# Re-partition of the 25 node blocks into the seven groups that pipeline the propagation and GRU rounds

A Trainium2 kernel in raw Bass, reviewed for correctness before it was run.

## The reference

~~~python
import numpy as np
import jax
import jax.numpy as jnp
def _softmax(x, axis=-1):
    return jax.nn.softmax(x, axis=axis)
def _gelu(x):
    return jax.nn.gelu(x, approximate=True)
def _silu(x):
    return jax.nn.silu(x)
def _sigmoid(x):
    return jax.nn.sigmoid(x)
def _layernorm(x, axis=-1, eps=1e-05):
    m = jnp.mean(x, axis=axis, keepdims=True)
    v = jnp.var(x, axis=axis, keepdims=True)
    return (x - m) / jnp.sqrt(v + eps)
def _scatter_add(tgt, idx, src, axis=0):
    return tgt.at[idx].add(src)
def _segment_sum(src, seg, n):
    return jax.ops.segment_sum(src, seg, n)
kernel_name = 'mk_gnn_preln_d2_gnn_r32_5c0507'
def setup_inputs(seed: int=0):
    np.random.seed(seed)
    _w = jnp.asarray
    def _rec_inputs():
        import jax
        import jax.numpy as jnp
        _gk = jax.random.key(seed)
        x = -0.000202 + 1 * jax.random.normal(jax.random.fold_in(_gk, 1), (3125, 64), jnp.float32)
        _s = jax.random.randint(jax.random.fold_in(_gk, 2), (50000,), 0, 3125, jnp.int32)
        _d = jax.random.randint(jax.random.fold_in(_gk, 3), (50000,), 0, 3125, jnp.int32)
        _loop = jnp.arange(3125, dtype=jnp.int32)
        src = jnp.concatenate([_s, _d, _loop])
        dst = jnp.concatenate([_d, _s, _loop])
        _o = jnp.argsort(dst, stable=True)
        src = src[_o]
        dst = dst[_o]
        edge_weight1 = -0.000414295 + 0.999828 * jax.random.normal(jax.random.fold_in(_gk, 13), (103125, 1), jnp.float32)
        return (x, src, dst, edge_weight1)
    x, src, dst, edge_weight1 = _rec_inputs()
    def _L0_gnn_setup():
        import jax, jax.numpy as jnp
        import numpy as np
        N_NODES = 3125
        N_EDGES = 50000
        IN_FEAT = 64
        OUT_FEAT = 64
        key = jax.random.key(seed)
        k1, k2, k3, k4, k5 = jax.random.split(key, 5)
        x = jax.random.normal(k1, (N_NODES, IN_FEAT), dtype=jnp.float32)
        row = jax.random.randint(k2, (N_EDGES,), 0, N_NODES, dtype=jnp.int32)
        col = jax.random.randint(k3, (N_EDGES,), 0, N_NODES, dtype=jnp.int32)
        col = jnp.where(col == row, (col + 1) % N_NODES, col)
        edge_index = jnp.stack([row, col], axis=0)
        W = jax.random.normal(k4, (2, IN_FEAT, OUT_FEAT), dtype=jnp.float32) * 0.05
        b = jax.random.normal(k5, (OUT_FEAT,), dtype=jnp.float32) * 0.05
        return {'x': x, 'edge_index': edge_index, 'W': W, 'b': b}
    _L0_gnn_all = _L0_gnn_setup()
    _L0_gnn_in = {k: v for k, v in _L0_gnn_all.items() if k in ('W', 'b')}
    del _L0_gnn_all
    def _L1_gnn_setup():
        import jax, jax.numpy as jnp
        import numpy as np
        N = 3125
        E = 50000
        H = 64
        T = 2
        def gru_cell(x, h, W_ih_t, W_hh_t, b_ih_t, b_hh_t):
            gi = x @ W_ih_t.T + b_ih_t
            gh = h @ W_hh_t.T + b_hh_t
            ir, iz, inn = jnp.split(gi, 3, axis=1)
            hr, hz, hn = jnp.split(gh, 3, axis=1)
            r = jax.nn.sigmoid(ir + hr)
            z = jax.nn.sigmoid(iz + hz)
            n = jnp.tanh(inn + r * hn)
            return (1.0 - z) * n + z * h
        key = jax.random.key(seed)
        ks = jax.random.split(key, 12)
        hv = jax.random.normal(ks[0], (N, H), dtype=jnp.float32)
        he = jax.random.normal(ks[1], (E, 1), dtype=jnp.float32)
        src = jax.random.randint(ks[2], (E,), 0, N, dtype=jnp.int32)
        dst = jax.random.randint(ks[3], (E,), 0, N, dtype=jnp.int32)
        s_msg = 1.0 / np.sqrt(2 * H + 1)
        W_msg = jax.random.uniform(ks[4], (T, 2 * H, 2 * H + 1), jnp.float32, -s_msg, s_msg)
        b_msg = jax.random.uniform(ks[5], (T, 2 * H), jnp.float32, -s_msg, s_msg)
        s_gru = 1.0 / np.sqrt(H)
        W_ih = jax.random.uniform(ks[6], (T, 3 * H, 2 * H), jnp.float32, -s_gru, s_gru)
        W_hh = jax.random.uniform(ks[7], (T, 3 * H, H), jnp.float32, -s_gru, s_gru)
        b_ih = jax.random.uniform(ks[8], (T, 3 * H), jnp.float32, -s_gru, s_gru)
        b_hh = jax.random.uniform(ks[9], (T, 3 * H), jnp.float32, -s_gru, s_gru)
        return {'hv': hv, 'he': he, 'src': src, 'dst': dst, 'W_msg': W_msg, 'b_msg': b_msg, 'W_ih': W_ih, 'W_hh': W_hh, 'b_ih': b_ih, 'b_hh': b_hh}
    _L1_gnn_all = _L1_gnn_setup()
    _L1_gnn_in = {k: v for k, v in _L1_gnn_all.items() if k in ('W_msg', 'b_msg', 'W_ih', 'W_hh', 'b_ih', 'b_hh')}
    del _L1_gnn_all
    return {'x': x, 'src': src, 'dst': dst, 'edge_weight1': edge_weight1, 'L0_gnn_W': _L0_gnn_in['W'], 'L0_gnn_b': _L0_gnn_in['b'], 'L1_gnn_W_msg': _L1_gnn_in['W_msg'], 'L1_gnn_b_msg': _L1_gnn_in['b_msg'], 'L1_gnn_W_ih': _L1_gnn_in['W_ih'], 'L1_gnn_W_hh': _L1_gnn_in['W_hh'], 'L1_gnn_b_ih': _L1_gnn_in['b_ih'], 'L1_gnn_b_hh': _L1_gnn_in['b_hh']}
def reference(x, src, dst, edge_weight1, L0_gnn_W, L0_gnn_b, L1_gnn_W_msg, L1_gnn_b_msg, L1_gnn_W_ih, L1_gnn_W_hh, L1_gnn_b_ih, L1_gnn_b_hh):
    import jax
    import jax.numpy as jnp
    def _L0_gnn_ref(x, edge_index, W, b):
        import jax, jax.numpy as jnp
        import numpy as np
        N_NODES = 3125
        N_EDGES = 50000
        IN_FEAT = 64
        OUT_FEAT = 64
        row, col = (edge_index[0], edge_index[1])
        ones = jnp.ones((edge_index.shape[1],), dtype=x.dtype)
        deg = jax.ops.segment_sum(ones, row, num_segments=N_NODES)
        dis = jnp.where(deg > 0, jax.lax.rsqrt(jnp.maximum(deg, 1.0)), 0.0)
        w = -(dis[row] * dis[col])
        def prop(h):
            return jax.ops.segment_sum(w[:, None] * h[row], col, num_segments=N_NODES)
        tx0 = x
        tx1 = prop(x)
        out = tx0 @ W[0] + tx1 @ W[1] + b
        return jax.nn.relu(out)
    def _L1_gnn_ref(hv, he, src, dst, W_msg, b_msg, W_ih, W_hh, b_ih, b_hh):
        import jax, jax.numpy as jnp
        import numpy as np
        N = 3125
        E = 50000
        H = 64
        T = 2
        def gru_cell(x, h, W_ih_t, W_hh_t, b_ih_t, b_hh_t):
            gi = x @ W_ih_t.T + b_ih_t
            gh = h @ W_hh_t.T + b_hh_t
            ir, iz, inn = jnp.split(gi, 3, axis=1)
            hr, hz, hn = jnp.split(gh, 3, axis=1)
            r = jax.nn.sigmoid(ir + hr)
            z = jax.nn.sigmoid(iz + hz)
            n = jnp.tanh(inn + r * hn)
            return (1.0 - z) * n + z * h
        n_nodes = hv.shape[0]
        n_rounds = W_msg.shape[0]
        for t in range(n_rounds):
            feat = jnp.concatenate([hv[dst], hv[src], he], axis=1)
            act = feat @ W_msg[t].T + b_msg[t]
            a = jax.ops.segment_sum(act, dst, num_segments=n_nodes)
            hv = gru_cell(a, hv, W_ih[t], W_hh[t], b_ih[t], b_hh[t])
        return hv
    edge_index = jnp.stack([src, dst])
    h = jnp.maximum(_layernorm(x, axis=-1), 0.0)
    x = x + _L0_gnn_ref(h, edge_index, L0_gnn_W, L0_gnn_b)
    h = jnp.maximum(_layernorm(x, axis=-1), 0.0)
    x = x + _L1_gnn_ref(h, edge_weight1, src, dst, L1_gnn_W_msg, L1_gnn_b_msg, L1_gnn_W_ih, L1_gnn_W_hh, L1_gnn_b_ih, L1_gnn_b_hh)
    return x
_drawn_inputs = setup_inputs
def setup_inputs(seed=0):
    import zlib
    import numpy as np
    out = dict(_drawn_inputs(seed))
    spreads = {}
    factors = {'L1_gnn_b_hh': 2.81}
    for name, (base, spread) in spreads.items():
        noise = np.random.default_rng([zlib.crc32(name.encode()), seed]).standard_normal(out[name].shape)
        drawn = base * np.exp(spread * noise) if base else spread * noise
        out[name] = jnp.asarray(drawn.astype(out[name].dtype))
    for name, factor in factors.items():
        out[name] = (out[name] * factor).astype(out[name].dtype)
    return out
~~~

## The kernel before

This version passed the check below.

Parts that the change does not touch are left out, as marked.

~~~python
import numpy as np
import concourse.bass as bass
import concourse.mybir as mybir
from concourse.alu_op_type import AluOpType as ALU
F32, BF16, FP16, I32 = mybir.dt.float32, mybir.dt.bfloat16, mybir.dt.float16, mybir.dt.int32
U32 = mybir.dt.uint32
ACT = mybir.ActivationFunctionType
AX = mybir.AxisListType
N, F, E = 3125, 64, 103125
P, NB = 125, 25
EROWS, EP = 125, 825
D = 13
SLOTS = 4
WCAP = 128 * SLOTS
KEYS = D * NB
KPAD = KEYS + 1
NPAIR = -(-N // (2 * D))
PAIRS = 8
TURNS = NPAIR // PAIRS
NW = 2 * NPAIR
RING = 4
DC = NW * D
NWT = 256
COUNT_MAX = 256
MAGIC = 1.5 * 2 ** 23
EPS = 1e-5
GROUPS = [range(0, 4), range(4, 8), range(8, 12), range(12, 16), range(16, 19), range(19, 22), range(22, 25)]
G, NG = 4, len(GROUPS)
PARTS = 3 * F
SLOT = 256
XW = F + 4
GATES = 4 * F
REC = 4
ACC = F + 2
PH_WORDS = 9010
def build_program(nc, x, src, dst, ew, w0, b0, wmsg, bmsg, wih, whh, bih, bhh, out):
    from contextlib import ExitStack
    ctx = ExitStack()
    sb = lambda name, shape, dt: ctx.enter_context(nc.sbuf_tensor(name, shape, dt))
    sem = lambda name: ctx.enter_context(nc.semaphore(name))
    recs = nc.dram_tensor("edge_records", (E * REC,), F32).ap()
    weight_sums = nc.dram_tensor("weight_sums", (3, DC * NB), F32).ap()
    feat_rows = nc.dram_tensor("feature_rows", (N, F), F32).ap()
    with ctx:
        counts = sb("counts", [128, NB, DC], BF16)
        xs = sb("xs", [P, NB, F], F32)
        state = sb("state", [P, NB, XW], F32)
        ident = sb("ident", [128, 128], F32)
        identb = sb("identb", [128, 128], BF16)
        w01 = sb("w01", [128, F], F32)
        bias0 = sb("bias0", [P, F], F32)
        wc1 = sb("wc1", [128, 2, 3 * F], F32)
        wc2 = sb("wc2", [XW, 2, GATES], F32)
        dis = sb("dis", [P, NB], F32)
        ndis = sb("ndis", [P, NB], F32)
        small = sb("small", [128, 64], F32)
        starts = sb("starts", [1, NWT], I32)
        flag_i = sb("flag_i", [1, 1], I32)
        phase = sb("phase", [128, PH_WORDS], F32)
        ps = ctx.enter_context(nc.psum_tensor("ps", [128, 8, 512], F32))
        class Carve:
            def __init__(self, flat, size):
                self.flat, self.at, self.size = flat, 0, size
            def __call__(self, words, parts=128, dt=F32):
                v = self.flat[0:parts, self.at:self.at + words]
                self.at += words
                assert self.at <= self.size, (self.at, self.size)
                return v if dt == F32 else v.bitcast(dt)
        flat = counts[:, :, :].rearrange("p a b -> p (a b)").bitcast(F32)
        e = Carve(flat, NB * DC // 2)
        dstx = e(EP + COUNT_MAX, dt=I32)
        srci = e(EP, dt=I32)
        wgt = e(EP)
        rec = e(EP * REC)
        key_b, key_q, tmp_a, tmp_b = e(EP), e(EP), e(EP), e(EP)
        he_r = e(EP)
        rows_i = e(2 * EP, dt=I32).rearrange("p (g n) -> p g n", g=2)
        junk = e(2 * EP).rearrange("p (g n) -> p g n", g=2)
        wih_n = e(4 * 128, parts=96).rearrange("p (t g k) -> p t g k", t=2, g=2)
        whh_n = e(4 * F, parts=96).rearrange("p (t g k) -> p t g k", t=2, g=2)
        wmsg_n = e(2 * 130).rearrange("p (t k) -> p t k", t=2)
        wihT = e(2 * 3 * F).rearrange("p (t k) -> p t k", t=2)
        ln_b = e(NB * F, parts=P).rearrange("p (b f) -> p b f", f=F)
        rec3 = rec.rearrange("p (n r) -> p n r", r=REC)
        rec16 = rec.bitcast(BF16).rearrange("p (n r) -> p n r", r=2 * REC)
        g_ = Carve(flat, NB * DC // 2)
        iota_n = g_(N, parts=P)
        hot_n = g_(N, parts=P)
        acc = g_(NB * ACC, parts=P).rearrange("p (b f) -> p b f", f=ACC)
        g_idx = g_(2, parts=P, dt=I32)
        g_idf, g_wgt = g_(1, parts=P), g_(1, parts=P)
        g_msg = g_(ACC, parts=P)
        g_rows = g_(NB * F, parts=P).rearrange("p (b f) -> p b f", f=F)
        b_ = Carve(phase[:, :], PH_WORDS)
        iota_k = b_(2 * KPAD * SLOTS // 2, dt=FP16).rearrange("p (w k j) -> p w k j", w=2, j=SLOTS)
        iota_s = b_(128 * SLOTS // 2, dt=FP16).rearrange("p (k j) -> p k j", j=SLOTS)
        record = b_(PAIRS * 2 * SLOTS * REC).rearrange("p (q w j r) -> p q w j r", q=PAIRS, w=2, r=REC)
        record16 = record.rearrange("p q w j r -> p (q w j r)").bitcast(BF16).rearrange(
            "p (q w j r) -> p q w j r", q=PAIRS, w=2, r=2 * REC)
        key_row = b_(RING * 2 * SLOTS, dt=FP16).rearrange("p (q r m) -> p q r m", q=RING, r=2)
        hot_s = b_(2 * 2 * SLOTS * 64, dt=BF16).rearrange("p (h w k j) -> p h w k j", h=2, w=2, j=SLOTS)
        hot_k = b_(2 * 2 * SLOTS * KPAD // 2, dt=BF16).rearrange("p (h w k j) -> p h w k j", h=2, w=2, j=SLOTS)
        herows = b_(RING * 2 * KEYS).rearrange("p (q w k) -> p q w k", q=RING, w=2)
        pair_off = b_(2 * NPAIR).rearrange("p (r n) -> p r n", r=2)
        zeros = b_((KEYS + 1) // 2 + 1, dt=BF16)
        r_ = Carve(phase[:, :], PH_WORDS)
        parts = [r_((NB * (PARTS + 1) + 1) // 2, dt=BF16)[:, 0:NB * (PARTS + 1)].rearrange(
            "p (b f) -> p b f", f=PARTS + 1) for _ in range(2)]
        x1 = [r_(G * 2 * F, parts=P).rearrange("p (b f) -> p b f", f=2 * F) for _ in range(2)]
        x2 = [r_(G * XW, parts=P).rearrange("p (b f) -> p b f", f=XW) for _ in range(2)]
        scaled = parts[1].rearrange("p b f -> p (b f)")[0:P, 0:2 * NB * F].bitcast(F32).rearrange("p (b f) -> p b f", f=F)
        wsums = phase[0:P, r_.at:r_.at + 3 * NB * NB].rearrange("p (k b c) -> p k b c", k=3, b=NB)
        assert 3 * NB * NB <= 4 * 2 * P + G * 4 * F
        xT = r_(4 * 2 * P).rearrange("p (b c n) -> p b c n", b=4, c=2)
        rz = r_(G * 2 * F, parts=P).rearrange("p (b f) -> p b f", f=2 * F)
        nn = r_(G * 2 * F, parts=P).rearrange("p (b f) -> p b f", f=2 * F)
        ua = r_(G * F, parts=P).rearrange("p (b f) -> p b f", f=F)
        ub = r_(G * F, parts=P).rearrange("p (b f) -> p b f", f=F)
        stat = r_(4 * G, parts=P).rearrange("p (k b) -> p k b", k=4)
        thr, cnt, rowi, rp = small[:, 0:2], small[:, 2:4], small[:, 4:6], small[:, 6:8]
        rowi_i, rowi_u = small[:, 8:10].bitcast(I32), small[:, 8:10].bitcast(U32)
        viol, dst0, ones_c = small[0:P, 18:20], small[0:P, 11:12], small[:, 12:13]
        flag_f, span = small[0:1, 14:15], small[0:1, 15:16]
        cnt2 = small[:, 16:18]
        rp_row = e(2 * NWT, parts=1)
        lns = sb("lns", [P, 4, NB], F32)
        ps_win = [ps[:, 2 * q:2 * q + 2, :] for q in range(2)]
        ps_deg, ps_misc = ps[:, 4, :], ps[:, 5, :]
        ps_wt = [ps[:, 6, :], ps[:, 7, :]]
        ps_sum = [ps[:, 2 * k:2 * k + 2, :].rearrange("p a (c f) -> p (a c) f", f=SLOT) for k in range(2)]
        ps_T = [ps[:, 4 + k, :].rearrange("p (s n) -> p s n", s=4) for k in range(2)]
        ps_G = [ps[:, 6 + k, 0:GATES] for k in range(2)]
        tails_set = sem("tails_set")
        dst_in, src_in, wgt_in, x_in = sem("dst_in"), sem("src_in"), sem("wgt_in"), sem("x_in")
        weights_in = sem("weights_in")
        ids_made, tables_made = sem("ids_made"), sem("tables_made")
        dve = sem("dve_done")
        pool = sem("pool_done")
        actc = sem("act_done")
        pec = sem("pe_done")
        rowidx_ready, rows_in = sem("rowidx_ready"), [sem("rows_in0"), sem("rows_in1")]
        keys_made = sem("keys_made")
        weights_rounded = sem("weights_rounded")
        viol_made = sem("viol_made")
        products_out = sem("products_out")
        centred, squared = sem("centred"), sem("squared")
        records_out = sem("records_out")
        starts_ready = sem("starts_ready")
        record_in = [sem(f"record_in{q}") for q in range(PAIRS)]
        keys_ready = sem("keys_ready")
        weights_ready = sem("weights_ready")
        hots_ready = sem("hots_ready")
        pair_summed = sem("pair_summed")
        pair_out = sem("pair_out")
        wsum_out = [sem(f"wsum_out{h}") for h in range(2)]
        wsum_in = sem("wsum_in")
        scaled_ready = sem("scaled_ready")
        features_ready = sem("features_ready")
        rounded = sem("rounded")
        counted = sem("counted")
        state_ready = sem("state_ready")
        sums_ready = sem("sums_ready")
        x1_state, x1_ready = sem("x1_state"), sem("x1_ready")
        trans_done = sem("trans_done")
        trans_out = sem("trans_out")
        gates_done = sem("gates_done")
        gates_out = sem("gates_out")
        tanh_in, tanh_out = sem("tanh_in"), sem("tanh_out")
        var_in, std_out = sem("var_in"), sem("std_out")
        result_ready, stored = sem("result_ready"), sem("stored")
        g_tables, g_rows_out, g_in, g_gathered = sem("g_tables"), sem("g_rows_out"), sem("g_in"), sem("g_gathered")
        g_weighed = sem("g_weighed")
        g_hot, g_summed, g_added, g_feats = sem("g_hot"), sem("g_summed"), sem("g_added"), sem("g_feats")
        def chain_of(eng, s):
            count = [0]
            def link(ins, wait=True):
                count[0] += 1
                ins.then_inc(s, 1)
                if wait:
                    eng.wait_ge(s, count[0])
                return count[0]
            link.count = count
            return link
        dst_rows = dst.rearrange("(r n) -> r n", n=EP)
        src_rows = src.rearrange("(r n) -> r n", n=EP)
        wgt_rows = ew.rearrange("(r n) o -> r (n o)", n=EP)
        out_v = out.rearrange("(b p) f -> p b f", p=P)
        N_WEIGHTS = 2 + 2 * 7
        def out_count(t, k):
            if isinstance(k, int) and k < 0:
                return out_count(t - 1, k + NB)
            return k + 1 if t == 0 else NB + 2 * NB * (t - 1) + 2 * (k + 1)
        def blocks(g):
            return slice(GROUPS[g][0], GROUPS[g][-1] + 1)
        def wsum_stores(h):
            return 16 * (NPAIR // RING + (NPAIR % RING > 2 * h))
        def products(g):
            return (nn, rz)[g % 2]
        chunks = [slice(0, 5), slice(5, 14), slice(14, NB)]
        SPLIT_ORDER = [(0, 0), (0, 1), (1, 0), (0, 2), (2, 0), (1, 1), (1, 2), (2, 1), (2, 2)]
        round_order = [s for s in SPLIT_ORDER if s[0] < 2]
        at = {}
        block = ctx.enter_context(nc.Block())
        @block.vector
        def _(v):
            link = chain_of(v, dve)
            tt, ts, stt = nc.vector.tensor_tensor, nc.vector.tensor_scalar, nc.vector.scalar_tensor_tensor
            red = nc.vector.tensor_reduce
            nc.vector.memset(dstx[96:128, EP:], 1 << 20).then_inc(tails_set, 1)
            nc.vector.memset(zeros, 0.0).then_inc(tails_set, 1)
            nc.vector.memset(wc2[:, :, :], 0.0).then_inc(tails_set, 1)
            nc.vector.memset(rec16[0:P, :, 7], 0.0).then_inc(tails_set, 1)
            nc.vector.memset(ones_c, 1.0).then_inc(tails_set, 1)
            link(nc.vector.memset(state[:, :, F + 2:], 1.0))
            v.wait_ge(dst_in, 48)
            link(nc.vector.tensor_copy(dst0, dstx[0:P, 0:1]))
            at["dst0"] = link.count[0]
            v.wait_ge(pec, 1)
            v.wait_ge(tables_made, 1)
            for g in range(2):
                link(ts(junk[:, g, 0:P], ps_misc[:, 0:P], thr[:, g:g + 1], 0.0, ALU.is_lt, ALU.add,
                        accum_out=cnt[:, g:g + 1]))
            link(ts(rowi, cnt, -1.0, 0.0, ALU.add, ALU.max))
            nc.vector.tensor_copy(rowi_i, rowi).then_inc(rowidx_ready, 1)
            v.wait_ge(src_in, 16)
            link(ts(key_q[0:P], srci[0:P], 1.0 / P, -0.5 + 0.5 / P, ALU.mult, ALU.add))
            link(ts(key_b[0:P], key_q[0:P], MAGIC, -MAGIC, ALU.add, ALU.add))
# ... lines 228 to 315 left out
            def sums_to_x1(t, g, fast):
                gb, n, K = blocks(g), len(GROUPS[g]), t * NG + g
                x = x1[K % 2][:, 0:n, F:]
                v.wait_ge(x1_state, K + 1)
# ... lines 320 to 337 left out
            def finish_first(g):
                gb, n = blocks(g), len(GROUPS[g])
                v.wait_ge(gates_out, out_count(0, GROUPS[g][-1]))
                bias = bias0[:, :].unsqueeze(1).broadcast_to([P, n, F])
                a, b, st = ua[:, 0:n], ub[:, 0:n], stat[:, :, 0:n]
# ... lines 343 to 353 left out
            def finish_gru(t, g):
                gb, n = blocks(g), len(GROUPS[g])
                v.wait_ge(gates_out, out_count(t, GROUPS[g][-1]))
                a, b = ua[:, 0:n], ub[:, 0:n]
                link(tt(a, rz[:, 0:n, 0:F], nn[:, 0:n, F:], ALU.mult))
# ... lines 359 to 363 left out
            def rounds(t, fast):
# ... lines 365 to 367 left out
                for g in range(NG + 1):
# ... lines 369 to 377 left out
                    elif fast:
                        link(i)
                        i = write_parts((t + 1) % 2, gb, state[:, gb, 0:F], ua[:, 0:len(GROUPS[g - 1])])
                    else:
                        link(i)
# ... lines 383 to 426 left out
        def _(g):
# ... lines 428 to 449 left out
            def x1_state_half(t, n):
                gb, size, K = blocks(n), len(GROUPS[n]), t * NG + n
                if t > 0:
                    g.wait_ge(state_ready, (t - 1) * NG + n + 1)
                if K >= 2:
                    g.wait_ge(trans_done, NB * ((K - 2) // NG) + GROUPS[(K - 2) % NG][-1] + 1)
                if t == 0:
                    gp.tensor_copy(x1[K % 2][:, 0:size, 0:F], state[:, gb, 0:F]).then_inc(x1_state, 1)
# ... lines 458 to 515 left out
        def _(a):
# ... lines 517 to 534 left out
            def transposes_out(t, k):
                K = t * NB + k
# ... lines 537 to 542 left out
            def gates_to_sbuf(t, g, k):
                n, K = k - GROUPS[g][0], t * NB + k
                a.wait_ge(gates_done, K + 1)
                if n == 0 and t * NG + g > 0:
# ... lines 547 to 558 left out
            def group_function(t, g):
                n = len(GROUPS[g])
                if t == 0:
                    a.wait_ge(var_in, g + 1)
# ... lines 563 to 566 left out
            def rounds(fast):
# ... lines 568 to 575 left out
                for t in range(3):
                    for g in range(NG):
                        for n, k in enumerate(GROUPS[g]):
                            transposes_out(t, k)
                            if t == 0 and g > 0 and n == 1:
# ... lines 581 to 615 left out
        def _(pe):
# ... lines 617 to 645 left out
            def transpose_block(t, k):
                g = [k in blocks_of for blocks_of in GROUPS].index(True)
                n, K = k - GROUPS[g][0], t * NG + g
                if n == 0:
                    pe.wait_ge(x1_ready, K + 1)
# ... lines 651 to 656 left out
            def gates_block(t, k):
                pe.wait_ge(trans_out, out_count(t, k))
                after_block(gates_out, t, k - 2)
                K = t * NB + k
# ... lines 661 to 671 left out
            def sums(t, g, k, sources):
                n, width = k - GROUPS[g][0], PARTS + 1 if t == 0 else PARTS
                for s in sources:
                    last = mm(ps_sum[(t * NG + g) % 2][:, n, 0:width], counts[0:P, s, k * P:k * P + 128],
                              parts[t % 2][0:P, s, 0:width], start=(s == 0 and n % 2 == 0), stop=(s == NB - 1),
                              skip_group_check=True)
                if k == GROUPS[g][-1] and sources[-1] == NB - 1:
                    last.then_inc(sums_ready, 1)
            def first_group(t):
                if t == 0:
                    for c, gb in enumerate(chunks):
                        pe.wait_ge(features_ready, c + 1)
                        for k in GROUPS[0]:
                            sums(0, 0, k, range(gb.start, gb.stop))
                    return
                pe.wait_ge(x1_ready, t * NG - 1)
                late = range(NG - 3, NG)
                pe.wait_ge(state_ready, t * NG - len(late))
                tail = GROUPS[NG - 1]
                for n, k in enumerate(GROUPS[0]):
                    sums(t, 0, k, range(0, GROUPS[late[0]][0]))
                    if n < len(tail):
                        step(t - 1, tail[n])
                    if n == len(tail):
                        gates_block(t - 1, NB - 1)
                for g in late:
                    pe.wait_ge(state_ready, (t - 1) * NG + g + 1)
                    for k in GROUPS[0]:
                        sums(t, 0, k, GROUPS[g])
            def other_group(t, g):
                if t * NG + g >= 2:
                    pe.wait_ge(x1_ready, t * NG + g - 1)
                before = GROUPS[g - 1]
                for n, k in enumerate(GROUPS[g]):
                    sums(t, g, k, range(NB))
                    if n < len(before):
                        step(t, before[n])
                for k in before[len(GROUPS[g]):]:
                    step(t, k)
            with pe.If(general == 0):
# ... lines 712 to 744 left out
                for t in range(3):
                    first_group(t)
                    for g in range(1, NG):
                        other_group(t, g)
                for k in GROUPS[NG - 1]:
                    step(2, k)
                gates_block(2, NB - 1)
# ... lines 752 to 770 left out
        def _(sp):
# ... lines 772 to 801 left out
            with sp.If(general == 0):
# ... lines 803 to 812 left out
                AHEAD = PAIRS - 1
# ... lines 814 to 849 left out
_INS = ["x", "src", "dst", "edge_weight1", "L0_gnn_W", "L0_gnn_b", "L1_gnn_W_msg", "L1_gnn_b_msg",
        "L1_gnn_W_ih", "L1_gnn_W_hh", "L1_gnn_b_ih", "L1_gnn_b_hh"]
def kernel(**inputs):
# ... lines 853 to 856 left out
    for name in _INS:
        a = np.ascontiguousarray(inputs[name])
        arrays[f"in_{name}"] = a
        args.append(nc.dram_tensor(f"in_{name}", a.shape, mybir.dt.from_np(a.dtype), kind="ExternalInput").ap())
    out = nc.dram_tensor("out", (N, F), F32, kind="ExternalOutput").ap()
# ... lines 862 to 864 left out
~~~

## The change

The change redraws the seven groups of node blocks from sizes 4,4,4,4,3,3,3 to 3,4,4,4,4,4,2. A shorter last group leaves less transpose, gate and finish work at the seam between two rounds. A first group of three still has one more block than the last group, so the remaining steps of the old round interleave with the first sums of the new one. All buffers keep their size, because no group exceeds `G = 4`.

~~~diff
--- before.py
+++ after.py
@@ -23,9 +23,9 @@
 NWT = 256
 COUNT_MAX = 256
 MAGIC = 1.5 * 2 ** 23
 EPS = 1e-5
-GROUPS = [range(0, 4), range(4, 8), range(8, 12), range(12, 16), range(16, 19), range(19, 22), range(22, 25)]
+GROUPS = [range(0, 3), range(3, 7), range(7, 11), range(11, 15), range(15, 19), range(19, 23), range(23, 25)]
 G, NG = 4, len(GROUPS)
 PARTS = 3 * F
 SLOT = 256
 XW = F + 4
~~~

## The check

The check is the build for the chip, then a run in the instruction-level simulator with its race detector on. The run must end, and the outputs must be finite and agree with the reference within bounds. The ways it can end:

A. it passes
B. a data race: two accesses to the same memory (SBUF, PSUM or DRAM) that nothing orders, a PSUM bank conflict among them
C. a semaphore race: a wait that different increments can meet, or an increment or clear that is not ordered with a wait and can change what the wait sees
D. deadlock or hang: instructions wait on each other for ever, whether the build finds the cycle, the simulator stops, or the run times out
E. NaN or inf turns up in an output or on the way
F. wrong values: finite, but they differ from the reference by more than the check allows
G. a read of memory that was never written or still holds another tile's data, or an access out of bounds
H. the build refuses the kernel: no space, an operand or instruction that the hardware rules do not allow, or a check of the builder such as low-precision accumulation
I. the chip stops the program with an error

## The review, before the run

Coverage first. The ranges are 0-2, 3-6, 7-10, 11-14, 15-18, 19-22 and 23-24. Every block from 0 to 24 appears once and in order. `NG` stays 7, so the parities `K % 2`, `(t * NG + g) % 2` and `products(g)` are unchanged.

**Seam between rounds (most dangerous).** In `first_group(t)`, `tail` is now 23,24 and `GROUPS[0]` is 0,1,2.
- The loop runs `step(t - 1, 23)` at n=0 and `step(t - 1, 24)` at n=1. At n=2, `if n == len(tail)` issues `gates_block(t - 1, NB - 1)`.
- That last call needs `len(GROUPS[0]) > len(tail)`. It was 4 > 3 and is now 3 > 2. Without it, `state_ready` for group 6 would never arrive and PE would hang.
- The early sources are `range(0, GROUPS[late[0]][0])`, which is 0..14. The wait `state_ready >= t * NG - 3` covers groups 0..3, also exactly 0..14.
- The late sources are 15-18, 19-22 and 23-24, each behind its own wait. The final source is 24, so `sources[-1] == NB - 1` still fires `sums_ready` once, on block 2.

**Unequal neighbours in `other_group`.** Group 1 has four blocks after a group of three; `if n < len(before)` skips the fourth step. Group 6 has two blocks after four; `before[len(GROUPS[g]):]` issues steps 21 and 22 afterwards. All 25 steps per round are issued in ascending order.

**Cyclic waits.** Group 3 of the old round must finish before PE enters the seam. Its last gate, block 14, is issued with step 15 in `other_group(t, 5)`. Group 4 ends at 18, whose gate goes out with step 19. Group 5 ends at 22, whose gate goes out with step 23 inside the seam, before its late wait. No wait precedes the work that satisfies it on the same queue.

**ACT hook.** `if t == 0 and g > 0 and n == 1` needs two blocks in every group after the first. The last group has exactly two, so n=1 is reached at block 24. A hidden hook at n == 2 would now be skipped for group 6. It is unlikely in rounds 1 and 2, because `rz` and `nn` are shared there. The previous group's function has to be issued before the next group's first gate evacuation, which falls at about n=1 if ACT trails by one block as PE does.

**PSUM sums.** Each `ps_sum` half holds four 256-word slots in two banks. `start=(s == 0 and n % 2 == 0)` clears a bank at slots 0 and 2. The odd slot then overwrites because its written bits are clear, as the Trainium skill's PSUM page describes. Groups of 2, 3 and 4 all obey this. Reuse waits for `x1_ready` of the group two earlier, in `other_group` and in `first_group` (`t * NG - 1`).

**x1 reuse.** Pool waits `trans_done` for `GROUPS[(K - 2) % NG][-1] + 1`, which is derived from the table. For K = t·NG that is block 22 of the old round, already issued. For K = t·NG+1 it is block 24, issued in the seam. DVE waits `x1_state >= K + 1` before writing its half.

**parts.** Rounds alternate the two buffers. DVE has waited for every `sums_ready` of the earlier round before rewriting one.

**Round 0 inputs.** `chunks` ends at 5, 14 and 25, independent of groups. Old groups ended at 3, 7, 11, 15 and new ones at 2, 6, 10, 14; each end still falls in the same chunk as before. Even a fixed group-to-chunk mapping would survive.

**Counts.** `out_count` works per block. `gates_to_sbuf`, `transpose_block` and `finish_*` derive `n` and slices from `GROUPS`.

**Memory and numerics.** Sizes use `G = 4`, so the carve is identical. Source order per output block is still ascending, so values should hardly move.

**Least trusted place:** hidden lines that may initialise part of `x2` or another group buffer only on first use. Group 0 now fills three slots where it filled four, so slot 3 could stay unwritten. The visible writers fill `0:size` or `0:n` for every group, and `state` carries all `XW` columns, which argues against it. The unseen remainder of the ACT loop comes next.

Chances: A 0.83, B 0.04, C 0.01, D 0.05, E 0.02, F 0.02, G 0.02, H 0.01, I 0.00.

Forecast: A.

## The result

The version passed the check.

## An earlier try

An earlier version of this change deadlocked:

~~~text
DeadlockException: Deadlock detected!
simulate(): machine quiescent with 49 timeline(s) still parked — deadlock:
  core 0 I-1836: parked on SemWait { wait: SyncWait { sync_type: semaphore, id: 147, ant_name: Some("trans_done"), wait_mode: sem_ge_imm, wait_value: Some(29), wait_reg: None }, receive_overhead_ns: 35 }
  core 0 I-1838: parked on DeviceAcquire { device: Engine { engine: Pool, component: WAIT_STAGE }, role: OTHER, parts: DeviceParts { mask: 65535, mode: 0 } }
  core 0 I-1840: parked on DeviceAcquire { device: Engine { engine: Pool, component: WAIT_STAGE }, role: OTHER, parts: DeviceParts { mask: 65535, mode: 0 } }
  core 0 I-2482: parked on SemWait { wait: SyncWait { sync_type: semaphore, id: 153, ant_name: Some("var_in"), wait_mode: sem_ge_imm, wait_value: Some(9), wait_reg: None }, receive_overhead_ns: 8 }
  core 0 I-2484: parked on DeviceAcquire { device: Engine { engine: Activation, component: WAIT_STAGE }, role: OTHER, parts: DeviceParts { mask: 65535, mode: 0 } }
  core 0 I-4735: parked on DeviceAcquire { device: Engine { engine: PE, component: WAIT_STAGE }, role: OTHER, parts: DeviceParts { mask: 65535, mode: 0 } }
[cut]
~~~

From that version to this one:

~~~diff
--- before.py
+++ after.py
@@ -18,19 +18,19 @@
 PAIRS = 8
 TURNS = NPAIR // PAIRS
 NW = 2 * NPAIR
 RING = 4
 DC = NW * D
 NWT = 256
 COUNT_MAX = 256
 MAGIC = 1.5 * 2 ** 23
 EPS = 1e-5
-GROUPS = [range(0, 4), range(4, 8), range(8, 12), range(12, 15), range(15, 18), range(18, 20), range(20, 22), range(22, 24), range(24, 25)]
+GROUPS = [range(0, 3), range(3, 7), range(7, 11), range(11, 15), range(15, 19), range(19, 23), range(23, 25)]
 G, NG = 4, len(GROUPS)
 PARTS = 3 * F
 SLOT = 256
 XW = F + 4
 GATES = 4 * F
 REC = 4
 ACC = F + 2
 PH_WORDS = 9010
 def build_program(nc, x, src, dst, ew, w0, b0, wmsg, bmsg, wih, whh, bih, bhh, out):
~~~

## Why

**What the earlier try decides.** That version had nine groups, the last being `range(24, 25)`.

Activation was parked on `var_in >= 9`. The printed line is `a.wait_ge(var_in, g + 1)` under `if t == 0`, so Activation was in `group_function(0, 8)`, the function of the one-block group. The loop before it holds `if t == 0 and g > 0 and n == 1:`. For g = 8, `n` takes only 0, so the guarded lines never ran on that trip.

The body of the guard is left out. If it issues the previous group's function, group 7 got none. Vector finishes groups in order, with group 7 before group 8. It would stop in `finish_first(7)` for Activation's answer and never post the ninth `var_in`. Activation, already past the place where group 7 was due, waits for that ninth post. Each then waits on the other.

The Pool line fits. The wait is `NB * ((K - 2) // NG) + GROUPS[(K - 2) % NG][-1] + 1`. With NG = 9 the value 29 is 25 + 3 + 1, so K - 2 = 9 and K = 11, which is group 2 of round 1. It needs the transpose of block 3 in round 1. PE issues that after `first_group(1)`, which waits for `state_ready` of all nine groups. Pool is therefore a follower, not the origin. The waits of Vector and PE are cut from the message, so this chain is the best reading and not a full proof.

**Why this version clears it.** The sizes are 3, 4, 4, 4, 4, 4, 2. Every group after the first has a block at `n == 1`; for group 6 it is block 24. The guarded lines run for g = 1 to 6.

**The seam on PE.** `if n == len(tail)` issues the last gate of rounds 0 and 1 and needs the first group to be longer than the last. Here 3 > 2, so steps 23 and 24 go out at n = 0 and 1, and the gate of block 24 at n = 2. Sizes 3 and 3 would leave that gate out, and the late `state_ready` wait would have no source (not run).

The early sources are `range(0, GROUPS[late[0]][0])`, blocks 0 to 14. The wait `pe.wait_ge(state_ready, t * NG - len(late))` covers groups 0 to 3, the same blocks. The late groups each have their own wait. `sums_ready` fires once, on block 2 with source 24.

**PSUM.** `start=(s == 0 and n % 2 == 0)` clears a bank's written bits at slots 0 and 2, and the odd slot's first matmul comes after and overwrites. The source s = 0 comes in ascending k both in chunked round 0 and in later rounds. Groups of two, three and four all keep this. A group of five would exceed the four slots (not run).

**Reuse of buffers.** Pool's `trans_done` value and `out_count(t, GROUPS[g][-1])` come from the table or from block numbers, so they follow the new bounds. `n` and the slices do too.

**What is not settled.** The body of the Activation guard, `step`, and much of Vector are left out. Whether this version is faster is not shown.

## On a chip

Nothing shown ran on a chip. The Trainium skill's PSUM page says that a wrong written-bit order gives wrong numbers with no error and that an overlap of two engines on one bank and quadrant raises a collision error, so the two-slots-per-bank sums and the ordering of their readers are places to compare on hardware. The pass speaks for the build, the simulated run and the simulator's race detector.

## The review in hindsight

The forecast was right. The step that carried most weight was "needs two blocks in every group after the first. The last group has exactly two, so n=1 is reached at block 24." The earlier try had a last group of one block and hung with Activation waiting in that group's function, which fits the sentence.

The seam check, "It was 4 > 3 and is now 3 > 2", closed another hang that a new table could cause.

The ranking is open to question. "Least trusted place" went to a possible first-use initialisation of `x2`, although the printed test on a literal `n == 1` was met with no margin: the last group has exactly the minimum. The review also took it as given that `step` for a block issues the gate of the block before; the separate `gates_block(2, NB - 1)` after the last step supports that, but the body is not printed.

## What to carry to other kernels

When a table of group sizes changes, list every test of a position inside a group against a literal, such as `n == 1`, and every test against another group's length, such as `n == len(tail)`, and confirm that each is still reached in every group that depends on it. A table with a one-block group can skip the trip that issues a neighbour's work; in the earlier try the stall showed up as parked instructions on several engines. When reading such a deadlock, turn each printed wait value back into a round and group through the line that computes it; this helps to separate the likely origin from the engines that merely queue behind it.
